# A change to a kernel

A Trainium2 kernel in raw Bass. Each change is traced through the code before it is run; then its result is given, and at the end why.

## The inputs

The reference program's inputs, by name, type and shape:

~~~text
x: float32 [16, 256, 2048]
ctx_4096: float32 [16, 256, 2048]
L0_ffn_W: float32 [2048, 2048]
L0_ffn_b: float32 [2048]
L0_ffn_A: float32 [64, 2048]
L0_ffn_B: float32 [2048, 64]
L0_ffn_gate_w: float32 [4, 2048]
L0_ffn_gate_b: float32 [4]
L1_xattn_conv_w: float32 [1, 2, 7]
L1_xattn_bn_gamma: float32 [1]
L1_xattn_bn_beta: float32 [1]
L1_ffn_router_weight: float32 [64, 2048]
L1_ffn_router_bias: float32 [64]
L1_ffn_expert_bias: float32 [64, 2048]
~~~

## The kernel

This version passes the check below. Parts that the changes do not touch are left out, as marked.

~~~python
import math
import numpy as np
import concourse.bass as bass
from concourse import mybir
from concourse.alu_op_type import AluOpType as ALU
from contextlib import ExitStack
FP32 = mybir.dt.float32
FP16 = mybir.dt.float16
BF16 = mybir.dt.bfloat16
UINT8 = mybir.dt.uint8
ACT = mybir.ActivationFunctionType
AX = mybir.AxisListType
P = 128
# ... lines 14 to 42 left out
def attention_phase(nc, x, ctx, xT, dft, x1, x1_squares, wT, w_rows, w_split, w_sums, w_cols, ctx_pairs, x_first, c_first, ident, vl, v_twice, last_squares, x_in2, c_in2, sums_out):
    NB, L, D = x.shape
    TT = L // P
    CW = 512
    CH = D // CW
    CT = CW // P
    TOPK = int(2 * np.log(L))
    STEPS = 2 * CH
# ... lines 51 to 56 left out
    PIECES = 2
# ... lines 58 to 60 left out
    sb = lambda name, shape, dt=FP32: stack.enter_context(nc.sbuf_tensor(name, shape, dt))
# ... lines 62 to 66 left out
    with stack:
# ... lines 68 to 84 left out
        top = [sb(f"top{i}", [P, CT, 16]) for i in range(2)]
# ... lines 86 to 99 left out
        parts, var = sb("var_parts", [P, TT, PIECES]), sb("var", [P, TT])
# ... lines 101 to 122 left out
        w_scaled, w_hi, w_lo, w_summed, w_sums_out = map(sem, ("w0_scaled", "w0_hi", "w0_lo", "w0_summed", "w0_sums_out"))
# ... lines 124 to 138 left out
        def least(h, n):
            return not isinstance(h, int) or h >= n
# ... lines 141 to 323 left out
        def _(pe):
# ... lines 325 to 329 left out
            def step(it, k):
# ... lines 331 to 362 left out
                if t is not None:
# ... lines 364 to 369 left out
                    for a in range(TT):
                        for j in range(CT):
                            mm = pe.transpose(by[:, a, j * P:(j + 1) * P], wk[s][:, j, a * P:(a + 1) * P], ident[:])
                    mm.then_inc(t_mm, 1)
                if f is not None:
# ... lines 375 to 377 left out
                    for j in range(CT):
                        for a in range(TT):
                            mm = pe.matmul(bx[:, j // 2, (j % 2) * L:(j % 2 + 1) * L], pf[s][:, a, j * P:(j + 1) * P], m_ic[:, a, :], start=a == 0, stop=a == TT - 1)
# ... lines 381 to 392 left out
        def _(act):
# ... lines 394 to 426 left out
            def mean(it, k, a):
# ... lines 428 to 530 left out
        def _(dve):
# ... lines 532 to 559 left out
            def step(it, k):
# ... lines 561 to 617 left out
                if t is not None:
# ... lines 619 to 623 left out
                    dve.tensor_tensor(we[:, 1, :], by[:, 0, :], wb[:], ALU.subtract).then_inc(fold_ok, 1)
                if f is not None:
# ... lines 626 to 628 left out
                    for half in range(2):
                        dve.wait_ge(c_sb, 2 * f + half + 1)
                        for j in (2 * half, 2 * half + 1):
                            dve.max(top[s][:, j, 0:8], co[s][:, j, :]).then_inc(top_a, 1)
# ... lines 633 to 638 left out
                        dve.wait_ge(ze_sum, t)
                    products(by[:], kf[s], pe_, ze_mul)
# ... lines 641 to 647 stand in the diff
    OT = KT
    R = loraT.shape[0]
    OG = w_split.shape[1]
    NG = gateT.shape[1] // KT - R
    GC = R + NG + 2
# ... lines 653 to 655 left out
    QT = T // P
    LAG, RING = 2, 4
    WR, WQ = 8, 4
    CR = 8
    NCH, CK = 4, KT // 4
    GT, GU = 4, 8
# ... lines 662 to 664 left out
    WINDOW = 16
    FRAC = keep / L
# ... lines 667 to 677 left out
    sb = lambda name, shape, dt=FP32: stack.enter_context(nc.sbuf_tensor(name, shape, dt))
    sems = []
    def sem(name):
        sems.append(nc.alloc_semaphore(name))
        return sems[-1]
    with stack:
# ... lines 684 to 687 left out
        ws = [sb(f"wq{i}", [P, KT // WQ, 2, P], FP16) for i in range(WR)]
# ... lines 689 to 691 left out
        top = sb("top2", [P, GU, WINDOW])
        rank, pick, vk = sb("rank", [P, WINDOW]), sb("pick_k", [P, GU, WINDOW]), sb("vk", [P, GU])
# ... lines 694 to 709 left out
        ident = sb("ident2", [P, P])
        ones = sb("ones", [P, P])
# ... lines 712 to 718 left out
        m3 = [sb(f"mean3_{i}", [P, QT]) for i in range(2)]
# ... lines 720 to 724 left out
        sc, nb = sb("sc", [P, QT, NG]), sb("nb", [P, QT, NG])
# ... lines 726 to 730 left out
        ps_t, ps_r, ps_g, ps_b = (stack.enter_context(nc.psum_tensor(n, [P, 512], FP32)) for n in ("ps_t", "ps_r", "ps_g", "ps_b"))
# ... lines 732 to 746 left out
        again = []
# ... lines 748 to 761 left out
        least = lambda i, n: not isinstance(i, int) or i >= n
# ... lines 763 to 870 left out
        def _(pe):
            def setup():
# ... lines 873 to 875 left out
                for k in range(KT):
                    mm = pe.matmul(ps_t[:, 0:GC], ones[:], g32[:, k, :], start=k == 0, stop=k == KT - 1)
# ... lines 878 to 884 left out
            def main(i, o, between={}):
# ... lines 886 to 895 left out
                if o == 0:
# ... lines 897 to 902 left out
                    for k in range(KT):
# ... lines 904 to 908 left out
                        mm = product(k, 0, xl, False)
                        if k % CK == CK - 1:
                            mm.then_inc(w_used, 1)
                else:
                    for k in range(KT):
# ... lines 914 to 917 left out
                        for a, x in ((0, xh), (1, xh), (0, xl)):
                            mm = product(k, a, x, k == 0 and a == 0 and x is xh)
# ... lines 920 to 930 left out
            def gates(i):
# ... lines 932 to 936 left out
                for k in range(KT):
                    for x, g in ((xh, gh), (xh, gl), (xl, gh)):
                        mm = pe.matmul(ps_g[0:GC, :], g[:, k, :], x[:, k, :], start=k == 0 and x is xh and g is gh, stop=k == KT - 1 and x is xl)
                mm.then_inc(g_mm, 1)
            def tokens(i):
# ... lines 942 to 952 left out
                for q in range(QT):
                    mm = pe.matmul(sq2[:, q:q + 1], red2[:, q * P:(q + 1) * P], ones[:, 0:1], start=True, stop=True)
                mm.then_inc(t_mm, 1)
            def rows(src, done):
                for q in range(QT):
                    mm = pe.matmul(ps_r[:, q * P:(q + 1) * P], src[:, q:q + 1].broadcast_to([P, P]), ident[:], start=True, stop=True)
                mm.then_inc(done, 1)
            def corrections(i):
# ... lines 961 to 971 left out
                for q in range(QT):
                    mm = pe.matmul(ps_b[:, q * P:(q + 1) * P], tb[:, q, :], ident16[:], start=True, stop=True)
                mm.then_inc(low_t, 1)
            def stats3(i):
                pe.wait_ge(part_ok, NCH * i)
                pe.wait_ge(r2_ok, i + 1)
                for q in range(QT):
                    mm = pe.matmul(ps_r[:, q:q + 1], red3[:, q * P:(q + 1) * P], ones[:, 0:1], start=True, stop=True)
                mm.then_inc(st3_mm, 1)
            def last_stats3():
# ... lines 982 to 985 left out
                for k in range(CK):
                    pe.wait_ge(sq_ok, NCH * NPAIR - 1 + k + 1)
                    for q in range(QT):
                        mm = pe.matmul(ps_r[:, q:q + 1], sq[:, k, q * P:(q + 1) * P], ones[:, 0:1], start=False, stop=k == CK - 1 and q == QT - 1)
# ... lines 990 to 1021 left out
        def _(act):
# ... lines 1023 to 1080 left out
            def count(i, q, n):
# ... lines 1082 to 1085 left out
                for u in range(GU):
# ... lines 1087 to 1090 left out
                    act.activation(signs[:, u // 2, t] if n == COUNTS - 1 else unused[u % 2][:], ct[k % CR][:, t], ACT.Sign, bias=guess[q % 2][:, u:u + 1], accum_out=above[q % 2][:, u:u + 1]).then_inc(sign_ok, 1)
                if n == COUNTS - 1:
# ... lines 1093 to 1095 left out
                    act.activation(kth[q % 2][:], above[q % 2][:], ACT.Identity, bias=half[:], scale=-0.5).then_inc(fin_ok, 1)
            def store_x(i, s, c):
                k = slice(c * CK, (c + 1) * CK)
                act.wait_ge(xn3_ok, 2 * (NCH * (i - 1) + c + 1))
                act.dma_start(xn3[bass.ds(i - 1, 1), :, k, :].rearrange("a p k t -> p (a k) t"), xr[s][:, k, :]).then_inc(x_out[s][c], 16)
            def store_masks(i, s):
                act.wait_ge(mask_ok, 2 * KT * i)
                act.dma_start(masks[bass.ds(i - 1, 1), :, :, :].rearrange("a p k t -> p (a k) t"), mk[s][:]).then_inc(m_out[s], 16)
# ... lines 1104 to 1110 stand in the diff
                    act.wait_ge(wsum_mm, OT // OG)
                    act.wait_ge(aug_hi, 2)
# ... lines 1113 to 1119 left out
                act.dma_start(xr[1 - s][:, k, :], x1[bass.ds(i + 1, 1), :, k, :].rearrange("a p k t -> p (a k) t")).then_inc(x_in[1 - s][c], 16)
# ... lines 1121 to 1566 left out
def exact_masks_phase(nc, ctx_in_time, xn3, masks, feat, again, keep):
    NPAIR, _, KT, T = ctx_in_time.shape
    L = T // 2
# ... lines 1570 to 1577 left out
    sb = lambda name, shape, dt=FP32: stack.enter_context(nc.sbuf_tensor(name, shape, dt))
    sems = []
    def sem(name):
        sems.append(nc.alloc_semaphore(name))
        return sems[-1]
    with stack:
# ... lines 1584 to 1586 left out
        top = sb("top_e", [P, 8])
        kept, other = sb("kept_e", [P, 2, L]), sb("other_e", [P, 2, L])
        four = sb("four_e", [P, 4, 2])
        set_ok, c_in, x_in, take_ok, mask_ok, stored, feat_ok, tile_ok = map(sem, (
# ... lines 1591 to 1611 left out
        def _(dve):
            dve.wait_ge(set_ok, 1)
            with dve.If(again[1] > 0):
                with dve.Fori(0, NPAIR) as i, dve.Fori(0, KT) as n:
# ... lines 1616 to 1651 left out
                    dve.tensor_tensor(other[:], x2, kept[:], ALU.subtract).then_inc(feat_ok, 1)
# ... lines 1653 to 1657 left out
                    dve.wait_ge(feat_ok, FEATURES * at + 6)
                    dve.tensor_copy(feat[:, :, bass.ds(2 * i, 2), bass.ds(n, 1)].rearrange("p q b k -> p q (b k)"), four[:]).then_inc(tile_ok, 1)
# ... lines 1660 to 1673 stand in the diff
    NH = KT // HK
# ... lines 1675 to 1681 stand in the diff
    sem = lambda name: stack.enter_context(nc.semaphore(name))
    with stack:
# ... lines 1684 to 1686 left out
        gc = [sb(f"gc{i}", [P, CK, T]) for i in range(NCH)]
        sq = [sb(f"sq3_{i}", [P, CK, T]) for i in range(NCH - 1)]
# ... lines 1689 to 1705 stand in the diff
        _, _, NB, J = feat.shape
        G = J // 2
        W = 2 * P
        N = NB * G * W
        TAPS = 7
# ... lines 1711 to 1722 stand in the diff
        back = po[2][:].rearrange("p (c h w) -> p c h w", c=2, h=2)
        raw = rw_ps[:, 0:QT * A].rearrange("p (q e) -> p q e", q=QT)
        x_in = [[sem(f"x3_in{i}_{c}") for c in range(NCH)] for i in range(2)]
# ... lines 1726 to 1734 stand in the diff
             "zrs_ok", "zsc_ok", "zbn_ok", "sig_ok", "back_mm", "a2_ok", "att_ok"))
        block = stack.enter_context(nc.Block())
        def pairs(eng, pair, tail):
            for i in range(NPAIR):
                pair(i, i % 2, i // 2)
            tail()
        is_last = lambda i: isinstance(i, int) and i == NPAIR - 1
        least = lambda i, n: not isinstance(i, int) or i >= n
        @block.sync
        def _(sp):
            def load_masks(i, s):
                sp.dma_start(mk[s][:], masks[bass.ds(i, 1), :, :, :].rearrange("a p k t -> p (a k) t")).then_inc(mk_in[s], 16)
                sp.dma_start(s3[s][:], rows3[1:2, bass.ds(i, 1), :].rearrange("r a t -> r (a t)")).then_inc(s3_in[s], 16)
# ... lines 1748 to 1760 stand in the diff
            def pair(i, s, u):
                load_means(i, s)
# ... lines 1763 to 1781 stand in the diff
                for c in range(NCH):
                    sp.wait_ge(out_ok, KT * (NPAIR - 1) + CK * (c + 1))
                    store(NPAIR - 1, c)
                for c in range(NCH):
                    sp.wait_ge(stored[c], 16 * NPAIR)
# ... lines 1787 to 1791 left out
        def _(pool):
            pool.memset(ones[:], 1.0).then_inc(k_set, 1)
            pool.memset(eps[:], EPS).then_inc(k_set, 1)
            pool.memset(rt[:, :, E:E + 1], 1.0).then_inc(k_set, 1)
# ... lines 1796 to 1808 stand in the diff
                pool.wait_ge(sq_ok, NCH * i + c + 1)
                pool.tensor_tensor(v[:, 0:HK, :], v[:, 0:HK, :], v[:, HK:CK, :], ALU.add).then_inc(half_ok, 1)
# ... lines 1811 to 1819 left out
            def tail():
                for h in range(NH):
                    product(NPAIR, 1, h)
            halve(0, 0)
            halve(0, 1)
# ... lines 1825 to 1831 stand in the diff
                for h in range(2):
                    mm = pe.transpose(yt[:, q, h * P:(h + 1) * P], fy[:, q, h, :, :].rearrange("p b g -> p (b g)"), ident[:])
            mm.then_inc(y_mm, 1)
            pe.wait_ge(y_ok, 1)
# ... lines 1836 to 1842 stand in the diff
            pe.wait_ge(s3_in[0], 16)
            pe.matmul(dev[:], ones[0:1, :], s3[0][:], start=True, stop=True).then_inc(dev_mm, 1)
            pe.wait_ge(sum_ok, 1)
            pe.matmul(tot[:, 0:2], ones[:], zs[:], start=True, stop=True).then_inc(mu_mm, 1)
            pe.wait_ge(zsq_ok, 2)
            pe.matmul(tot[:, 2:4], ones[:], var[:], start=True, stop=True).then_inc(zvar_mm, 1)
            pe.wait_ge(sig_ok, 1)
            for c in range(2):
                for h in range(2):
                    mm = pe.transpose(back[:, c, h, :], z[:, c, h * P:(h + 1) * P], ident[:])
            mm.then_inc(back_mm, 1)
            def deviation(i, s, u):
# ... lines 1855 to 1857 left out
                pe.matmul(dev[:], ones[0:1, :], s3[s][:], start=True, stop=True).then_inc(dev_mm, 1)
            def bias(i, s, u, k):
                if k >= RING:
                    pe.wait_ge(out_ok, KT * (i - 1) + k - RING + 1)
# ... lines 1862 to 1870 stand in the diff
                    pe.wait_ge(lg_ok, i)
                for k in range(c * CK, (c + 1) * CK):
                    pe.matmul(lw[0:A, :], rt[:, k, :], xr[s][:, k, :], start=k == 0, stop=False)
            def squares(i, c):
                pe.wait_ge(half_ok, NCH * i + c + 1)
                for k in range(HK):
                    mm = pe.matmul(lw[0:A, :], rsq[:], sq[c % (NCH - 1)][:, k, :], start=False, stop=c == NCH - 1 and k == HK - 1)
                if c == NCH - 1:
                    mm.then_inc(lg_mm, 1)
# ... lines 1880 to 1900 stand in the diff
                    deviation(i + 1, 1 - s, u + s)
                squares(i, 2)
                biases(6, 7, 8)
                squares(i, 3)
# ... lines 1905 to 1911 stand in the diff
                    mm = pe.transpose(raw[:, q, :], lgs[:, q * P:(q + 1) * P], ident[0:A, 0:A])
                mm.then_inc(tr_mm, 1)
# ... lines 1914 to 1918 left out
            def tail():
                for k in range(KT):
                    bias(NPAIR, 1, NPAIR // 2 - 1, k)
            logits(0, 0, 0)
            logits(0, 0, 1)
            squares(0, 0)
# ... lines 1925 to 1931 stand in the diff
            act.activation(rsum[:], rw_ps[:, 0:E], ACT.Copy).then_inc(rsum_ok, 1)
            for c in range(2):
# ... lines 1934 to 1936 left out
                act.activation(zz, z[:, c, :], ACT.Square, accum_out=var[:, c:c + 1]).then_inc(zsq_ok, 1)
            act.wait_ge(zvar_mm, 1)
            act.activation(rs[:], tot[:, 2:4], ACT.Sqrt, bias=eps[:], scale=1.0 / N).then_inc(zstd_ok, 1)
            act.wait_ge(bn_ok, 4)
            act.activation(z, z, ACT.Sigmoid).then_inc(sig_ok, 1)
            def gates(i, s, c):
                if least(i, 1):
                    act.wait_ge(u_ok, NH * (i - 1) + CH * (c + 1))
                for k in range(c * CK, (c + 1) * CK):
                    for bb in range(2):
                        b = 2 * i + bb
                        t = slice(bb * L, (bb + 1) * L)
                        g = act.activation(gc[c][:, k - c * CK, t], mk[s][:, k, t], ACT.Identity, bias=att[:, 1, k % 2, bass.ds(b, 1), k // 2], scale=att[:, 0, k % 2, bass.ds(b, 1), k // 2])
                g.then_inc(g_ok, 1)
            def squares(i, s, c):
                act.wait_ge(x3_ok, NH * i + CH * (c + 1))
                if c == NCH - 1:
                    act.wait_ge(sq0_mm, i + 1)
                elif least(i, 1):
                    act.wait_ge(lg_mm, i)
                act.activation(sq[c % (NCH - 1)][:], xr[s][:, c * CK:(c + 1) * CK, :], ACT.Square).then_inc(sq_ok, 1)
            def pair(i, s, u):
# ... lines 1959 to 1965 left out
                    gates(i + 1, 1 - s, 1)
                act.wait_ge(lg_mm, i + 1)
# ... lines 1968 to 1973 stand in the diff
                    gates(i + 1, 1 - s, 3)
                act.wait_ge(var_ok, i + 1)
                act.activation(r4[:], r4[:], ACT.Sqrt, bias=eps[:]).then_inc(std_ok, 1)
                act.wait_ge(arg_ok, i + 1)
# ... lines 1978 to 1991 stand in the diff
                gates(0, 0, c)
# ... lines 1993 to 1996 left out
        def _(dve):
            dve.wait_ge(gate_in, 64)
            split = lambda q: feat[:, q, :, :].rearrange("p b (g h) -> p h b g", h=2)
            dve.tensor_copy(fy[:, 0, :, :, :], split(0)).then_inc(fy_ok, 1)
            dve.tensor_scalar(fy[:, 1, :, :, :], split(1), 1.0 / keep, None, ALU.mult).then_inc(fy_ok, 1)
            dve.tensor_copy(fy[:, 2, :, :, :], split(2)).then_inc(fy_ok, 1)
            dve.tensor_tensor(fy[:, 3, :, :, :], split(3), split(1), ALU.subtract).then_inc(fy_ok, 1)
            dve.wait_ge(fy_ok, 4)
            dve.tensor_scalar(fy[:, 3, :, :, :], fy[:, 3, :, :, :], 1.0 / (L - keep), None, ALU.mult).then_inc(fy_ok, 1)
# ... lines 2006 to 2019 left out
            dve.tensor_reduce(zs[:], z, AX.X, ALU.add).then_inc(sum_ok, 1)
            dve.wait_ge(mu_mm, 1)
            dve.tensor_scalar(mu[:], tot[:, 0:2], 1.0 / N, None, ALU.mult).then_inc(mu_ok, 1)
            dve.wait_ge(mu_ok, 1)
            for c in range(2):
                dve.tensor_scalar(z[:, c, :], z[:, c, :], mu[:, c:c + 1], None, ALU.subtract).then_inc(cen_ok, 1)
            dve.wait_ge(zstd_ok, 1)
            dve.reciprocal(rs[:], rs[:]).then_inc(rs_ok, 1)
            dve.wait_ge(rs_ok, 1)
            dve.tensor_scalar(rs[:], rs[:], gm[:], None, ALU.mult).then_inc(sc_ok, 1)
            dve.wait_ge(sc_ok, 1)
            dve.wait_ge(zsq_ok, 2)
            for c in range(2):
                dve.tensor_scalar(z[:, c, :], z[:, c, :], rs[:, c:c + 1], bt[:], ALU.mult, ALU.add).then_inc(bn_ok, 1)
# ... lines 2034 to 2037 left out
            dve.tensor_copy(att[:, 1, :, :, :].rearrange("p h b g -> p h (b g)"), back[:, 1, :, :]).then_inc(a2_ok, 1)
# ... lines 2039 to 2045 stand in the diff
                    dve.wait_ge(g_ok, NCH * i + c + 1)
# ... lines 2047 to 2050 left out
                dve.tensor_tensor(up[:], gc[c][:, h % CH * HK:(h % CH + 1) * HK, :], dev[:].unsqueeze(1).broadcast_to([P, HK, T]), ALU.add).then_inc(u_ok, 1)
                dve.wait_ge(u_ok, NH * i + h + 1)
                if h % CH == 0:
                    dve.wait_ge(x_in[s][c], 16 * (u + 1))
                dve.tensor_tensor(xr[s][:, k, :], up[:], xr[s][:, k, :], ALU.mult).then_inc(x3_ok, 1)
            def output(i, s, k):
                n = KT * (i - 1) + k
# ... lines 2058 to 2064 stand in the diff
                dve.wait_ge(tr_mm, i + 1)
# ... lines 2066 to 2071 stand in the diff
                dve.wait_ge(step_ok, n + 2)
                dve.scalar_tensor_tensor(r4[:], raw[:, :, E + 1], 1.0 / D, msq[:], ALU.mult, ALU.subtract).then_inc(var_ok, 1)
                dve.tensor_tensor(lm[:], bc(mean), row(rsum), ALU.mult).then_inc(step_ok, 1)
                dve.wait_ge(step_ok, n + 3)
                dve.tensor_tensor(lt[:], raw[:, :, 0:E], lm[:], ALU.subtract).then_inc(step_ok, 1)
                if not is_last(i):
                    x3(i + 1, 1 - s, u + s, 2)
                dve.wait_ge(step_ok, n + 4)
                dve.wait_ge(std_ok, i + 1)
                dve.reciprocal(r4[:], r4[:]).then_inc(step_ok, 1)
                dve.wait_ge(step_ok, n + 5)
                dve.tensor_tensor(lt[:], lt[:], bc(r4), ALU.mult).then_inc(step_ok, 1)
                dve.wait_ge(step_ok, n + 6)
                dve.tensor_tensor(lt[:], lt[:], row(rb), ALU.add).then_inc(step_ok, 1)
                dve.wait_ge(step_ok, n + 7)
                dve.tensor_reduce(mx[:], lt[:], AX.X, ALU.max).then_inc(step_ok, 1)
                dve.wait_ge(step_ok, n + 8)
                dve.tensor_tensor(lt[:], lt[:], bc(mx), ALU.subtract).then_inc(arg_ok, 1)
# ... lines 2090 to 2092 left out
                dve.tensor_reduce(mx[:], sc[:], AX.X, ALU.add).then_inc(step_ok, 1)
                dve.wait_ge(step_ok, n + 9)
                dve.reciprocal(mx[:], mx[:]).then_inc(step_ok, 1)
# ... lines 2096 to 2118 stand in the diff
                        for k in tiles:
                            output(i, 1 - s, k)
                def ahead(h):
# ... lines 2122 to 2127 stand in the diff
                x3(i, s, u, 7)
                outputs(3, 4, 5, 6)
# ... lines 2130 to 2138 stand in the diff
                x3(0, 0, 0, h)
            pairs(dve, pair, tail)
def autocorrelation_lora_ffn_channel_attention_experts(nc, t):
    NB, L, D = t["x"].shape
    KEEP = int(np.floor(0.6 * L))
    KEEP += KEEP % 2
    pairs_shape = (NB // 2, P, D // P, 2 * L)
    scratch = lambda name, shape, dt=FP32: nc.dram_tensor(name, shape, dt, kind="Internal").ap()
# ... lines 2147 to 2153 stand in the diff
    stack = ExitStack()
    sb = lambda name, shape, dt=FP32: stack.enter_context(nc.sbuf_tensor(name, shape, dt))
    sem = lambda name: stack.enter_context(nc.semaphore(name))
    with stack:
        feat, bad, flag = sb("feat", [P, 4, NB, D // P]), sb("bad", [P, 1]), sb("flag", [1, 1], mybir.dt.int32)
        att = sb("att", [P, 2, 2, NB, D // P // 2])
        cw, gm, bt, ident = sb("cw", [P, 14]), sb("bn_g", [P, 1]), sb("bn_b", [P, 1]), sb("ident3", [P, P])
        gate_in = sem("kb_in")
        gate_tiles = cw, gm, bt, ident
        x_in = [sem(f"x1_in0_{c}") for c in range(4)]
        c_in = [sem(f"c_in{n}") for n in range(8)]
        sums_out = [sem(f"sums_out{p}") for p in range(2)]
        with nc.sbuf_tensor("x_first", [P, D // P, 2 * L], FP32) as x_first, nc.sbuf_tensor("c_first", [P, 8, 2 * L], FP32) as c_first, \
# ... lines 2167 to 2176 stand in the diff
    fold_e, fold_o, ic, iz = [m.astype(np.float32) for m in dft_constants(L)]
    segments = D // (2 * P)
    order = time_of_column(L)
    to_pairs = lambda v: v.reshape(NB // 2, 2, L, D // P, P).transpose(0, 4, 3, 1, 2).reshape(NB // 2, P, D // P, 2 * L)
    neighbours = np.zeros((P, 2, P), np.float32)
    for row in range(P):
        if row % segments:
# ... lines 2184 to 2193 stand in the diff
        wT=L0_ffn_W.T, w_rows=L0_ffn_W, loraT=L0_ffn_B.T, ffn_b=L0_ffn_b.reshape(D // P, P).T,
        gateT=np.concatenate([L0_ffn_A, L0_ffn_gate_w]).T.reshape(D // P, P, -1).transpose(1, 0, 2).reshape(P, -1), gate_b=L0_ffn_gate_b,
# ... lines 2196 to 2202 stand in the diff
    nc = bacc.Bacc("TRN2", target_bir_lowering=False, num_devices=1)
    arrays = {n: np.ascontiguousarray(a) for n, a in layouts(**{n: np.asarray(a) for n, a in inputs.items()}).items()}
    t = {n: nc.dram_tensor(n, a.shape, FP32, kind="ExternalInput").ap() for n, a in arrays.items()}
    NB, L, D = arrays["x"].shape
    t["out_pairs"] = nc.dram_tensor("out_pairs", (NB // 2, P, D // P, 2 * L), FP32, kind="ExternalOutput").ap()
    autocorrelation_lora_ffn_channel_attention_experts(nc, t)
    r = run_bass_kernel_spmd(nc, [arrays], core_ids=[0])
    out = r.results[0]["out_pairs"].reshape(NB // 2, P, D // P, 2, L)
    in_columns = out.transpose(0, 3, 4, 2, 1).reshape(NB, L, D)
    return np.ascontiguousarray(in_columns[:, np.argsort(time_of_column(L))])
~~~

## The check

Each version is built for the chip and then run in the instruction-level simulator with its race detector on. The run must end, and the outputs must be finite and agree with the reference within bounds. A version can fail by a data race, a semaphore race, a deadlock, NaN or inf, wrong values, a read of memory that it has not written, or a refusal by the build. The simulator fills memory that was never written with NaN and refuses most reads of bytes that still belong to an earlier tile.

## Change 1, to the kernel above

~~~diff
--- before.py
+++ after.py
@@ -641,7 +641,7 @@
             steps(step)
     nc.clear_and_free_semaphores(sems)
     nc.all_engine_barrier()
-def ffn_phase(nc, x1, x1_squares, w_split, w_sums, w_cols, loraT, bias, gateT, gate_b, ctxT, ident_d, xn3, rows3, masks, feat, keep, bad, flag, gate_tiles, gate_in, conv_w, gamma, beta, x_first, c_first, x_in_first, c_in, sums_out):
+def ffn_phase(nc, x1, x1_squares, w_split, w_sums, w_cols, loraT, bias, gateT, gate_b, ctxT, ident_d, xn3, rows3, means3, masks, feat, keep, bad, flag, gate_tiles, gate_in, conv_w, gamma, beta, x_first, c_first, x_in_first, c_in, sums_out):
     NPAIR, _, KT, T = x1.shape
     L = T // 2
     D = KT * P
@@ -1104,7 +1104,7 @@
             def store_rows(i, s):
                 act.wait_ge(std3, i)
                 with nc.allow_non_contiguous_dma(reason="a value per token"):
-                    act.dma_start(rows3[0:1, bass.ds(i - 1, 1), :].rearrange("r a (q p) -> p (r a q)", p=P), m3[s][:]).then_inc(row_out, 16)
+                    act.dma_start(means3[bass.ds(i - 1, 1), :, :].rearrange("a p q -> p (a q)"), m3[s][:]).then_inc(row_out, 16)
                     act.dma_start(rows3[1:2, bass.ds(i - 1, 1), :].rearrange("r a (q p) -> p (r a q)", p=P), s3[:]).then_inc(row_out, 16)
             def load_x1(i, s, u, c):
                 if first(i):
@@ -1660,14 +1660,15 @@
                     dve.wait_ge(tile_ok, at + 1)
     nc.clear_and_free_semaphores(sems)
     nc.all_engine_barrier()
-def gates_and_experts_phase(nc, feat, gate_tiles, gate_in, shift_d, keep, xn3, rows3, masks, att, routerT, router_b, expert_b, tail_rows, out):
+def gates_and_experts_phase(nc, feat, gate_tiles, gate_in, shift_d, keep, xn3, rows3, means3, masks, att, routerT, router_b, expert_b, out):
     NPAIR, _, KT, T = xn3.shape
     L = T // 2
     D = KT * P
     QT = T // P
     E = routerT.shape[1]
     A = E + 2
-    B = A + 1
+    W_UP, B_UP, C_UP = 8192.0, 64.0, 16.0
+    C_ROW, DOWN = W_UP * B_UP / C_UP, 1.0 / (W_UP * B_UP)
     NCH = 4
     CK = KT // NCH
     HK = 2
@@ -1675,7 +1676,7 @@
     CH = CK // HK
     TOP = 8
     RING = 3
-    STEPS = 14 + 2 * QT
+    STEPS = 15 + QT
     stack = ExitStack()
     sb = lambda name, shape, dt=FP32: stack.enter_context(nc.sbuf_tensor(name, shape, dt))
     pb = lambda name, shape: stack.enter_context(nc.psum_tensor(name, shape, FP32))
@@ -1689,17 +1690,19 @@
         ost = [sb(f"ost{i}", [P, CK, T]) for i in range(NCH)]
         rt = sb("rt", [P, KT, A])
         rsq = sb("rsq", [P, A])
-        eb = sb("eb", [B, D])
-        pick = sb("pick", [B, P])
+        e_hi, e_lo = sb("e_hi", [P, D], FP16), sb("e_lo", [A, D], FP16)
         rb, rsum = sb("rb", [P, E]), sb("rsum", [P, E])
         ones, eps = sb("ones3", [P, P]), sb("eps3", [P, 1])
-        lgs, wds = sb("lgs", [A, T]), [sb(f"wds{i}", [B, T]) for i in range(2)]
+        lgs = sb("lgs", [A, T])
+        w_both, w_hi = [sb(f"w_both{i}", [P, T], FP16) for i in range(2)], [sb(f"w_hi{i}", [A, T], FP16) for i in range(2)]
+        m3, cs = [sb(f"m3_{i}", [P, QT]) for i in range(2)], sb("c_sum", [P, QT])
+        c16, ex = sb("c_hi", [P, QT], FP16), sb("c_parts", [P, E + 2 * QT])
         a1 = [sb(f"a1_{i}", [P, T]) for i in range(2)]
         mean, msq, r4 = sb("mean4", [P, QT]), sb("msq4", [P, QT]), sb("r4", [P, QT])
         mx, ws, rw = sb("mx4", [P, QT]), sb("ws4", [P, QT]), sb("rw4", [P, QT])
         lt, sc, lm = sb("lt", [P, QT, E]), sb("sc4", [P, QT, E]), sb("lm", [P, QT, E])
         top = sb("top4", [P, QT, TOP])
-        wd = sb("wd", [P, QT, A])
+        wd = sb("wd", [P, QT, 2, E])
         lw, rw_ps, dev, up = pb("lw", [P, 512]), pb("rw_ps", [P, 512]), pb("dev3", [P, 512]), pb("up", [P, HK, T])
         po = [pb(f"po{i}", [P, T]) for i in range(RING)]
         cw, gm, bt, ident = gate_tiles
@@ -1711,12 +1714,15 @@
         PAD = TAPS // 2
         assert NB * G == P
         flat = lambda v: v[:].rearrange("p k t -> p (k t)")
+        eb = flat(ost[NCH - 1])
+        ex2 = ex[:, E:].rearrange("p (q r) -> p q r", r=2)
+        assert CK * T == D and 2 * E == P
         fy = flat(ost[0])[:, 0:8 * P].rearrange("p (q h b g) -> p q h b g", q=4, h=2, b=NB)
         z = flat(ost[0])[:, 8 * P:8 * P + 2 * W].rearrange("p (c w) -> p c w", c=2)
         zz = flat(ost[0])[:, 8 * P + 2 * W:8 * P + 3 * W]
         shift = flat(ost[2])[:, 0:2 * P].rearrange("p (e w) -> p e w", e=2)
         y = flat(ost[1])[:, 0:4 * (W + 2 * PAD)].rearrange("p (q w) -> p q w", q=4)
-        zs, mu, var, rs = sb("z_sum", [P, 2]), sb("z_mu", [P, 2]), sb("z_var", [P, 2]), sb("z_rs", [P, 2])
+        zs, mu, var, rs = [lm[:, 0, 2 * n:2 * n + 2] for n in range(4)]
         yt = up[:].rearrange("p k (a w) -> p (k a) w", w=W)
         halo = po[0][:, 0:8 * PAD].rearrange("p (e q w) -> p e q w", e=2, q=4)
         tot = po[1][:, 0:4]
@@ -1726,9 +1732,9 @@
         mk_in, s3_in, m3_in = ([sem(f"{n}{i}") for i in range(2)] for n in ("mk3_in", "s3_in", "m3_in"))
         stored = [sem(f"out_stored{i}") for i in range(NCH)]
         (k_in, k_set, rsum_mm, rsum_ok, g_ok, dev_mm, u_ok, x3_ok, sq_ok, half_ok, sq0_mm, lg_mm, lg_ok, tr_mm, step_ok, var_ok, std_ok, arg_ok, exp_ok, wd_ok,
-         wt_mm, wds_ok, ab_mm, a1_ok, prod_ok, bias_mm, out_ok) = map(sem, (
+         wd2_ok, wt_mm, both_ok, low_ok, wds_ok, rw_ok, ex_ok, ex_mm, e_hi_ok, e_lo_ok, ab_mm, a1_ok, prod_ok, bias_mm, out_ok) = map(sem, (
              "k3_in", "k3_set", "rsum_mm", "rsum_ok", "g3_ok", "dev3_mm", "u3_ok", "x3_ok", "sq3_ok", "sq3_half", "sq0_mm", "lg_mm", "lg_ok", "tr_mm", "step_ok", "var4_ok", "std4_ok", "arg_ok", "exp_ok", "wd_ok",
-             "wt3_mm", "wds_ok", "ab_mm", "a1_ok", "prod_ok", "bias_mm", "out_ok"))
+             "wd2_ok", "wt3_mm", "w_both_ok", "w_low_ok", "wds_ok", "rw_ok", "c_parts_ok", "c_parts_mm", "e_hi_ok", "e_lo_ok", "ab_mm", "a1_ok", "prod_ok", "bias_mm", "out_ok"))
         (shift_in, fy_ok, y_mm, y_ok, halo_mm, halo_ok, tap_ok, sum_ok, mu_mm, mu_ok, cen_ok, zsq_ok, zvar_mm, zstd_ok,
          rs_ok, sc_ok, bn_ok, sig_ok, back_mm, a2_ok, att_ok) = map(sem, (
              "shift_in", "fy_ok", "y_mm", "y_ok", "halo_mm", "halo_ok", "tap_ok", "z_sum_ok", "mu_mm", "mu_ok", "cen_ok", "zsq_ok", "zvar_mm", "zstd_ok",
@@ -1748,13 +1754,12 @@
             sp.dma_start(shift, shift_d).then_inc(shift_in, 16)
             sp.dma_start(rt[:, :, 0:E], routerT.rearrange("(k p) e -> p k e", p=P)).then_inc(k_in, 16)
             sp.dma_start(rb[:], router_b.partition_broadcast(P)).then_inc(k_in, 16)
-            sp.dma_start(eb[0:E, :], expert_b).then_inc(k_in, 16)
-            sp.dma_start(eb[E:B, :], tail_rows[:, 0:D]).then_inc(k_in, 16)
-            sp.dma_start(pick[E:B, :], tail_rows[:, D:D + P]).then_inc(k_in, 16)
+            for h in range(2):
+                sp.dma_start(eb[h * E:(h + 1) * E, :], expert_b).then_inc(k_in, 16)
             def store(i, c):
                 sp.dma_start(out[bass.ds(i, 1), :, c * CK:(c + 1) * CK, :].rearrange("a p k t -> p (a k) t"), ost[c][:]).then_inc(stored[c], 16)
             def load_means(i, s):
-                sp.dma_start(wds[s][A:B, :], rows3[0:1, bass.ds(i, 1), :].rearrange("r a t -> r (a t)")).then_inc(m3_in[s], 16)
+                sp.dma_start(m3[s][:], means3[bass.ds(i, 1), :, :].rearrange("a p q -> p (a q)")).then_inc(m3_in[s], 16)
             def load_x(i, s, c):
                 k = slice(c * CK, (c + 1) * CK)
                 sp.dma_start(xr[s][:, k, :], xn3[bass.ds(i, 1), :, k, :].rearrange("a p k t -> p (a k) t")).then_inc(x_in[s][c], 16)
@@ -1763,19 +1768,19 @@
                 if not is_last(i):
                     if least(i, 1):
                         n_gates = counted(sp, NH * i)
-                        sp.wait_ge(k_in, 80)
+                        sp.wait_ge(k_in, 64)
                         sp.wait_ge(u_ok, n_gates)
                     load_masks(i + 1, 1 - s)
                 for c in range(NCH):
                     if not is_last(i):
                         if least(i, 1):
                             n_used = counted(sp, NH * (i - 1) + CH * (c + 1))
-                            sp.wait_ge(k_in, 80)
+                            sp.wait_ge(k_in, 64)
                             sp.wait_ge(prod_ok, n_used)
                         load_x(i + 1, 1 - s, c)
                     if least(i, 1):
                         n_out = counted(sp, KT * (i - 1) + CK * (c + 1))
-                        sp.wait_ge(k_in, 80)
+                        sp.wait_ge(k_in, 64)
                         sp.wait_ge(out_ok, n_out)
                         store(i - 1, c)
             def tail():
@@ -1796,13 +1801,17 @@
             pool.memset(rt[:, :, E + 1:A], 0.0).then_inc(k_set, 1)
             pool.memset(rsq[:, 0:E + 1], 0.0).then_inc(k_set, 1)
             pool.memset(rsq[:, E + 1:A], 1.0).then_inc(k_set, 1)
-            pool.memset(pick[0:E, :], 0.0).then_inc(k_set, 1)
+            pool.memset(ex[:], 0.0).then_inc(k_set, 1)
+            pool.wait_ge(k_set, 7)
+            pool.memset(e_lo[E:A, :], C_ROW).then_inc(k_set, 1)
             def product(i, s, h):
                 c = h // CH
                 if h == 0:
                     pool.wait_ge(a1_ok, i)
                 if h % CH == 0 and least(i, 2):
                     pool.wait_ge(stored[c], 16 * (i - 1))
+                elif h % CH == 0 and c == NCH - 1:
+                    pool.wait_ge(e_lo_ok, 1)
                 pool.tensor_tensor(ost[c][:, h % CH * HK:(h % CH + 1) * HK, :], xr[s][:, h * HK:(h + 1) * HK, :], a1[s][:].unsqueeze(1).broadcast_to([P, HK, T]), ALU.mult).then_inc(prod_ok, 1)
             def halve(i, c):
                 v = sq[c % (NCH - 1)]
@@ -1825,7 +1834,7 @@
             pairs(pool, pair, tail)
         @block.tensor
         def _(pe):
-            pe.wait_ge(k_set, 7)
+            pe.wait_ge(k_set, 8)
             pe.wait_ge(gate_in, 64)
             for q in range(4):
                 pe.wait_ge(fy_ok, 5)
@@ -1836,7 +1845,7 @@
             pe.wait_ge(shift_in, 16)
             pe.matmul(halo[:, 0, :, :], shift[:, 0, :], y[:, :, W:W + PAD], start=True, stop=True)
             pe.matmul(halo[:, 1, :, :], shift[:, 1, :], y[:, :, PAD:2 * PAD], start=True, stop=True).then_inc(halo_mm, 1)
-            pe.wait_ge(k_in, 80)
+            pe.wait_ge(k_in, 64)
             for k in range(KT):
                 mm = pe.matmul(rw_ps[:, 0:E], ones[:], rt[:, k, 0:E], start=k == 0, stop=k == KT - 1)
             mm.then_inc(rsum_mm, 1)
@@ -1862,9 +1871,13 @@
                 elif least(i, 2):
                     pe.wait_ge(out_ok, KT * (i - 1))
                 if k == 0:
-                    pe.wait_ge(wds_ok, i)
-                    pe.wait_ge(m3_in[s], 16 * (u + 1))
-                pe.matmul(po[(KT * s + k) % RING][:], eb[:, k * P:(k + 1) * P], wds[s][:], start=True, stop=True).then_inc(bias_mm, 1)
+                    pe.wait_ge(e_lo_ok, 1)
+                    pe.wait_ge(wds_ok, 2 * i)
+                    pe.wait_ge(low_ok, i)
+                elif k == 1:
+                    pe.wait_ge(a1_ok, i)
+                pe.matmul(po[(KT * s + k) % RING][:], e_hi[:, k * P:(k + 1) * P], w_both[s][:], start=True, stop=False)
+                pe.matmul(po[(KT * s + k) % RING][:], e_lo[:, k * P:(k + 1) * P], w_hi[s][:], start=False, stop=True).then_inc(bias_mm, 1)
             def logits(i, s, c):
                 pe.wait_ge(x3_ok, NH * i + CH * (c + 1))
                 if c == 0 and least(i, 1):
@@ -1880,21 +1893,30 @@
                 elif c == 0:
                     mm.then_inc(sq0_mm, 1)
             def weights(i, s):
-                pe.wait_ge(wd_ok, i + 1)
+                rw_all, parts = po[(KT * s + 1) % RING], po[(KT * s + 2) % RING]
+                if least(i, 1):
+                    pe.wait_ge(out_ok, KT * i)
+                pe.wait_ge(wd2_ok, i + 1)
                 for q in range(QT):
-                    mm = pe.transpose(rw_ps[0:A, q * P:(q + 1) * P], wd[:, q, :], ident[:])
+                    mm = pe.transpose(rw_ps[:, q * P:(q + 1) * P], wd[:, q, :, :].rearrange("p h e -> p (h e)"), ident[:])
                 mm.then_inc(wt_mm, 1)
-                pe.wait_ge(wds_ok, i + 1)
-                pe.matmul(rw_ps[:], pick[0:A, :], wds[s][0:A, :], start=True, stop=True).then_inc(ab_mm, 1)
+                pe.wait_ge(rw_ok, i + 1)
+                for q in range(QT):
+                    mm = pe.matmul(rw_all[:, q * P:(q + 1) * P], rw[:, q:q + 1].broadcast_to([P, P]), ident[:], start=True, stop=True)
+                mm.then_inc(ab_mm, 1)
+                pe.wait_ge(ex_ok, 2 * (i + 1))
+                for q in range(QT):
+                    mm = pe.transpose(parts[0:A, q * P:(q + 1) * P], ex[:, 2 * q:2 * q + A], ident[:])
+                mm.then_inc(ex_mm, 1)
             def pair(i, s, u):
                 earlier = least(i, 1)
                 def biases(*tiles):
                     if earlier:
                         for k in tiles:
                             bias(i, 1 - s, u + s - 1, k)
-                biases(0, 1, 2)
                 squares(i, 1)
                 logits(i, s, 2)
+                biases(0, 1, 2)
                 biases(3, 4, 5)
                 logits(i, s, 3)
                 if not is_last(i):
@@ -1905,7 +1927,7 @@
                 biases(9, 10, 11, 12, 13, 14, 15)
                 pe.wait_ge(lg_ok, i + 1)
                 if earlier:
-                    pe.wait_ge(a1_ok, i)
+                    pe.wait_ge(low_ok, i)
                 else:
                     pe.wait_ge(rsum_ok, 1)
                 for q in range(QT):
@@ -1925,7 +1947,7 @@
             pairs(pe, pair, tail)
         @block.scalar
         def _(act):
-            act.wait_ge(k_set, 7)
+            act.wait_ge(k_set, 8)
             act.wait_ge(y_mm, 1)
             act.activation(y[:, :, PAD:PAD + W], yt, ACT.Copy).then_inc(y_ok, 1)
             act.wait_ge(rsum_mm, 1)
@@ -1968,6 +1990,9 @@
                 if least(i, 1):
                     act.wait_ge(tr_mm, i)
                 act.activation(lgs[:], lw[0:A, :], ACT.Copy).then_inc(lg_ok, 1)
+                if not least(i, 1):
+                    act.wait_ge(k_in, 64)
+                    act.activation(e_hi[:], eb, ACT.Copy, scale=B_UP).then_inc(e_hi_ok, 1)
                 if follows:
                     gates(i + 1, 1 - s, 2)
                     squares(i + 1, 1 - s, 0)
@@ -1978,14 +2003,20 @@
                 act.activation(sc[:], lt[:], ACT.Exp).then_inc(exp_ok, 1)
                 if follows:
                     squares(i + 1, 1 - s, 1)
+                act.wait_ge(wd_ok, QT * (i + 1))
+                act.activation(wd[:, :, 1, :], wd[:, :, 0, :], ACT.Copy).then_inc(wd2_ok, 1)
                 act.wait_ge(wt_mm, i + 1)
                 if least(i, 2):
                     act.wait_ge(bias_mm, KT * (i - 1))
-                act.activation(wds[s][0:A, :], rw_ps[0:A, :], ACT.Copy).then_inc(wds_ok, 1)
+                act.activation(w_both[s][:], rw_ps[:], ACT.Copy, scale=W_UP).then_inc(both_ok, 1)
                 act.wait_ge(ab_mm, i + 1)
                 if least(i, 2):
                     act.wait_ge(prod_ok, NH * (i - 1))
-                act.activation(a1[s][:], rw_ps[:], ACT.Identity, bias=ones[:, 0:1]).then_inc(a1_ok, 1)
+                act.activation(a1[s][:], po[(KT * s + 1) % RING][:], ACT.Identity, bias=ones[:, 0:1]).then_inc(a1_ok, 1)
+                act.wait_ge(both_ok, i + 1)
+                act.activation(w_hi[s][0:E, :], w_both[s][0:E, :], ACT.Copy).then_inc(wds_ok, 1)
+                act.wait_ge(ex_mm, i + 1)
+                act.activation(w_hi[s][E:A, :], po[(KT * s + 2) % RING][E:A, :], ACT.Copy).then_inc(wds_ok, 1)
             act.wait_ge(att_ok, 1)
             act.wait_ge(mk_in[0], 16)
             for c in range(NCH):
@@ -2039,7 +2070,7 @@
             dve.wait_ge(a2_ok, 1)
             dve.tensor_tensor(att[:, 0, :, :, :].rearrange("p h b g -> p h (b g)"), back[:, 0, :, :], att[:, 1, :, :, :].rearrange("p h b g -> p h (b g)"), ALU.subtract).then_inc(att_ok, 1)
             dve.wait_ge(att_ok, 1)
-            dve.wait_ge(k_in, 80)
+            dve.wait_ge(k_in, 64)
             def x3(i, s, u, h):
                 c, k = h // CH, slice(h * HK, (h + 1) * HK)
                 if h % CH == 0:
@@ -2058,7 +2089,10 @@
                 dve.wait_ge(bias_mm, n + 1)
                 dve.wait_ge(prod_ok, NH * (i - 1) + k // HK + 1)
                 o = ost[k // CK][:, k % CK, :]
-                dve.tensor_tensor(o, o, po[(KT * s + k) % RING][:], ALU.add).then_inc(out_ok, 1)
+                dve.scalar_tensor_tensor(o, po[(KT * s + k) % RING][:], DOWN, o, ALU.mult, ALU.add).then_inc(out_ok, 1)
+            def low_weights(i, s):
+                dve.wait_ge(both_ok, i)
+                dve.scalar_tensor_tensor(w_both[s][E:P, :], rw_ps[E:P, :], W_UP, w_both[s][E:P, :], ALU.mult, ALU.subtract).then_inc(low_ok, 1)
             def routing(i, s, u):
                 bc = lambda m: m[:].unsqueeze(2).broadcast_to([P, QT, E])
                 row = lambda m: m[:].unsqueeze(1).broadcast_to([P, QT, E])
@@ -2066,6 +2100,8 @@
                 n = STEPS * i
                 if least(i, 1):
                     dve.wait_ge(wt_mm, i)
+                    dve.wait_ge(ab_mm, i)
+                    dve.wait_ge(ex_mm, i)
                 dve.tensor_scalar(mean[:], raw[:, :, E], 1.0 / D, None, ALU.mult).then_inc(step_ok, 1)
                 dve.wait_ge(step_ok, n + 1)
                 dve.tensor_tensor(msq[:], mean[:], mean[:], ALU.mult).then_inc(step_ok, 1)
@@ -2096,23 +2132,28 @@
                 dve.wait_ge(step_ok, n + 10)
                 dve.tensor_tensor(sc[:], sc[:], bc(mx), ALU.mult).then_inc(step_ok, 1)
                 n_ready = counted(dve, n + 11)
-                dve.wait_ge(k_in, 80)
+                dve.wait_ge(k_in, 64)
                 dve.wait_ge(step_ok, n_ready)
                 for q in range(QT):
                     dve.max(top[:, q, :], sc[:, q, :]).then_inc(step_ok, 1)
                     n_ready = counted(dve, n + 11 + q + 1)
-                    dve.wait_ge(k_in, 80)
+                    dve.wait_ge(k_in, 64)
                     dve.wait_ge(step_ok, n_ready)
                 for q in range(QT):
-                    dve.scalar_tensor_tensor(wd[:, q, 0:E], sc[:, q, :], top[:, q, TOP - 1:TOP], sc[:, q, :], ALU.is_ge, ALU.mult).then_inc(step_ok, 1)
-                    dve.wait_ge(step_ok, n + 11 + QT + q + 1)
+                    dve.scalar_tensor_tensor(wd[:, q, 0, :], sc[:, q, :], top[:, q, TOP - 1:TOP], sc[:, q, :], ALU.is_ge, ALU.mult).then_inc(wd_ok, 1)
                 dve.tensor_reduce(ws[:], top[:], AX.X, ALU.add).then_inc(step_ok, 1)
-                dve.wait_ge(step_ok, n + 12 + 2 * QT)
-                dve.tensor_tensor(rw[:], r4[:], ws[:], ALU.mult).then_inc(step_ok, 1)
-                dve.wait_ge(step_ok, n + 13 + 2 * QT)
-                dve.tensor_copy(wd[:, :, E + 1], rw[:]).then_inc(step_ok, 1)
-                dve.wait_ge(step_ok, n + 14 + 2 * QT)
-                dve.scalar_tensor_tensor(wd[:, :, E], mean[:], -1.0, rw[:], ALU.mult, ALU.mult).then_inc(wd_ok, 1)
+                dve.wait_ge(step_ok, n + 12 + QT)
+                dve.tensor_tensor(rw[:], r4[:], ws[:], ALU.mult).then_inc(rw_ok, 1)
+                dve.wait_ge(rw_ok, i + 1)
+                dve.scalar_tensor_tensor(cs[:], mean[:], -1.0, rw[:], ALU.mult, ALU.mult).then_inc(step_ok, 1)
+                dve.wait_ge(step_ok, n + 13 + QT)
+                dve.wait_ge(m3_in[s], 16 * (u + 1))
+                dve.tensor_tensor(cs[:], cs[:], m3[s][:], ALU.add).then_inc(step_ok, 1)
+                dve.wait_ge(step_ok, n + 14 + QT)
+                dve.tensor_scalar(c16[:], cs[:], C_UP, None, ALU.mult).then_inc(step_ok, 1)
+                dve.wait_ge(step_ok, n + 15 + QT)
+                dve.tensor_copy(ex2[:, :, 0], c16[:]).then_inc(ex_ok, 1)
+                dve.scalar_tensor_tensor(ex2[:, :, 1], cs[:], C_UP, c16[:], ALU.mult, ALU.subtract).then_inc(ex_ok, 1)
             def pair(i, s, u):
                 def outputs(*tiles):
                     if least(i, 1):
@@ -2122,6 +2163,8 @@
                     if not is_last(i):
                         x3(i + 1, 1 - s, u + s, h)
                 x3(i, s, u, 4)
+                if least(i, 1):
+                    low_weights(i, 1 - s)
                 x3(i, s, u, 5)
                 x3(i, s, u, 6)
                 outputs(0, 1, 2)
@@ -2130,9 +2173,13 @@
                 ahead(0)
                 outputs(7, 8, 9)
                 ahead(1)
+                if not least(i, 1):
+                    dve.wait_ge(e_hi_ok, 1)
+                    dve.scalar_tensor_tensor(e_lo[0:E, :], eb[0:E, :], B_UP, e_hi[0:E, :], ALU.mult, ALU.subtract).then_inc(e_lo_ok, 1)
                 outputs(10, 11, 12, 13, 14, 15)
                 routing(i, s, u)
             def tail():
+                low_weights(NPAIR, 1)
                 for k in range(KT):
                     output(NPAIR, 1, k)
             for h in range(4):
@@ -2147,7 +2194,7 @@
     x1, xn3 = scratch("x1_pairs", pairs_shape), scratch("xn3_pairs", pairs_shape)
     x1_squares = scratch("x1_squares", (NB // 2, P, 2 * L))
     masks = scratch("mask_pairs", pairs_shape, UINT8)
-    rows3 = scratch("rows3", (2, NB // 2, 2 * L))
+    rows3, means3 = scratch("rows3", (2, NB // 2, 2 * L)), scratch("means3", (NB // 2, P, 2 * L // P))
     w_split = scratch("w_split", (D // 512, 512 // P, P, D // P, 2, P), FP16)
     w_sums, w_cols = scratch("w_sums", (P, D * D // (P * 512))), scratch("w_cols", (P, D * D // (P * 512)))
     dft = [t[n] for n in ("dft_e", "dft_o", "dft_ic", "dft_iz", "identity")]
@@ -2167,10 +2214,10 @@
                 nc.sbuf_tensor("x1_squares1", [P, L], FP32) as last_squares:
             v_last = [feat[:, 2 * p:2 * p + 2, :, :].rearrange("p q b k -> p (q b k)") for p in range(2)]
             attention_phase(nc, t["x"], t["ctx"], t["xT"], dft, x1, x1_squares, t["wT"], t["w_rows"], w_split, w_sums, w_cols, t["ctx_pairs"], x_first, c_first, ident, v_last, att[:].rearrange("p a h b k -> p (a h b k)"), last_squares, x_in, c_in, sums_out)
-            again = ffn_phase(nc, x1, x1_squares, w_split, w_sums, w_cols, t["loraT"], t["ffn_b"], t["gateT"], t["gate_b"], t["ctx_pairs"], t["identity"], xn3, rows3, masks, feat, KEEP, bad, flag,
+            again = ffn_phase(nc, x1, x1_squares, w_split, w_sums, w_cols, t["loraT"], t["ffn_b"], t["gateT"], t["gate_b"], t["ctx_pairs"], t["identity"], xn3, rows3, means3, masks, feat, KEEP, bad, flag,
                               gate_tiles, gate_in, t["conv_w"], t["bn_gamma"], t["bn_beta"], x_first, c_first, x_in, c_in, sums_out)
         exact_masks_phase(nc, t["ctx_in_time"], xn3, masks, feat, again, KEEP)
-        gates_and_experts_phase(nc, feat, gate_tiles, gate_in, t["neighbours"], KEEP, xn3, rows3, masks, att, t["routerT"], t["router_b"], t["expert_b"], t["tail_rows"], t["out_pairs"])
+        gates_and_experts_phase(nc, feat, gate_tiles, gate_in, t["neighbours"], KEEP, xn3, rows3, means3, masks, att, t["routerT"], t["router_b"], t["expert_b"], t["out_pairs"])
 def layouts(x, ctx_4096, L0_ffn_W, L0_ffn_b, L0_ffn_A, L0_ffn_B, L0_ffn_gate_w, L0_ffn_gate_b, L1_xattn_conv_w, L1_xattn_bn_gamma,
             L1_xattn_bn_beta, L1_ffn_router_weight, L1_ffn_router_bias, L1_ffn_expert_bias):
     NB, L, D = x.shape
@@ -2184,10 +2231,6 @@
             neighbours[row - 1, 0, row] = 1.0
         if row % segments != segments - 1:
             neighbours[row + 1, 1, row] = 1.0
-    tail_rows = np.zeros((3, D + P), np.float32)
-    tail_rows[0, :D] = 1.0
-    tail_rows[1, D:] = 1.0
-    tail_rows[2, :D] = 1.0
     return dict(
         x=np.concatenate([x[:, :L // 2], x[:, :L // 2 - 1:-1]], 1), ctx=np.concatenate([ctx_4096[:, :L // 2], ctx_4096[:, :L // 2 - 1:-1]], 1), xT=x.transpose(0, 2, 1)[:, :, order],
         ctx_pairs=to_pairs(ctx_4096[:, order]), ctx_in_time=to_pairs(ctx_4096),
@@ -2196,7 +2239,7 @@
         conv_w=L1_xattn_conv_w, bn_gamma=L1_xattn_bn_gamma, bn_beta=L1_xattn_bn_beta,
         routerT=L1_ffn_router_weight.T, router_b=L1_ffn_router_bias, expert_b=L1_ffn_expert_bias,
         dft_e=fold_e, dft_o=fold_o, dft_ic=ic, dft_iz=iz,
-        identity=np.eye(P, dtype=np.float32), neighbours=neighbours, tail_rows=tail_rows)
+        identity=np.eye(P, dtype=np.float32), neighbours=neighbours)
 def kernel(**inputs):
     import concourse.bacc as bacc
     from concourse.bass_utils import run_bass_kernel_spmd
~~~

### Trace

1. Hunks in order.
- `ffn_phase` gains `means3`; `store_rows` sends `m3[s]` there instead of to `rows3[0:1]`.
- The last phase drops `tail_rows`, `B`, `pick`, `eb` and `wds`. It gains `e_hi`, `e_lo`, `w_both`, `w_hi`, `m3`, `cs`, `c16`, `ex`. `wd` becomes `[P, QT, 2, E]` and `STEPS` is `15 + QT`.
- `eb` is a view of `ost[3]`; `zs, mu, var, rs` are views of `lm`.
- Eight semaphores are added; `k_in` waits go 80 to 64, `k_set` 7 to 8.
- Pool: memsets of `ex` and `e_lo[E:A]`, and a wait on `e_lo_ok`.
- PE: two FP16 matmuls per bias; `weights` uses two `po` banks; `biases(0, 1, 2)` moves after `logits(i, s, 2)`.
- ACT: `e_hi`, the copy inside `wd`, `w_both`, `a1` from `po`, two writes of `w_hi`.
- DVE: `low_weights`, `e_lo`, a new end of `routing`, scaled `output`.
- Callers and layouts follow.

2. Shapes. `CK * T == D` with CK = D/512 forces T = 512, and the tile lists to 15 give KT = 16. So D = 2048, QT = 4, G = 8, NB = 16, NPAIR = 8, E = 64, A = 66, NH = 8, CH = 2.

3. Is the arithmetic the same? The old result was `x*(1+rw)` plus expert sum, `-mean*rw` and token mean. Now `w_both` rows 0-63 hold fp16(8192w) and rows 64-127 its residual, both against fp16(64e) in `e_hi`. `e_lo` rows 0-63 hold the residual of 64e against `w_hi`, and rows 64-65 hold 8192*64/16 = 32768, inside fp16 range, against 16c split in two. `DOWN` is 1/(8192*64). The missing low-by-low term is tiny, and `rw_all` gives rw[n] on every partition, so `a1` is 1+rw as before.

4. Do the `ex` windows line up? `ex` has 72 columns and `ex2[:, q, r]` is column 64+2q+r. The transpose takes columns 2q to 2q+65, so output rows 64 and 65 are 64+2q and 65+2q. At q = 3 the end is 72 exactly. Rows 0-63 come from memset zeros or earlier parts and nobody reads them. Bounds and initialization both hold.

5. Token means. `store_rows` writes `[P, QT]` and `load_means` reads the same layout, so `cs + m3` agree per token. At i = 0, SP's `load_means` opens its pair without a wait. For i = 2, `m3[0]` is overwritten; SP has by then passed `out_ok` 16 in pair 1, and those outputs used `w_hi`, hence `ex`, hence the `m3[0]` read. The wait `16 * (u + 1)` gives 16, 16, 32, ..., 64. The tail calls of `store_rows` are left out.

6. Space, in bytes, taking the left-out `xr`, `mk`, `s3` as 65536, 16384, 4096 from their use: with `gc` 32768, `sq` 24576, `ost` 32768 that is 176128. `rt`, `rsq` 4488; `e_hi`, `e_lo` 8192; `rb`, `rsum`, `ones`, `eps` 1028; `lgs` 2048; `w_both`, `w_hi` 4096; `m3`, `cs`, `c16`, `ex` 344; `a1` 4096; six small tiles 96; `lt`, `sc`, `lm` 3072; `top` 128; `wd` 2048. The inner sum is 205764; outer tiles add 6728, giving 212492. The Trainium skill's SBUF page gives about 208 KiB usable. That leaves about 340. Rounding small tiles to 32 would cost about 340, nearly all of it. It fits, narrowly. PSUM stays at 3+2+3 = 8 banks.

7. Start counts. `k_in`: router, bias, two halves of `eb`, 64. `k_set`: ones, eps, two of `rt`, two of `rsq`, `ex` make 7, `e_lo` 8. All printed waits match.

8. Can `ost[3]` be overwritten while it is `eb`? The gate aliases use `ost[0..2]` only. ACT reads after `k_in` 64, DVE after `e_hi_ok`, and the first product into `ost[3]` (pair 1, h = 6) waits `e_lo_ok` 1. From pair 2 `stored` governs. Ordered.

9. `lm` views: `zs` to `rs` are used before `att_ok`; the first `lm` write is in `routing(0)`, after DVE's `att_ok` wait and `tr_mm`. The PE reads of `zs` and `var` precede `mu_mm` and `zvar_mm`, which lead to `att_ok`.

10. `step_ok` per pair: through `sc` 11; four maxima 15; `ws` 16; `cs` 17; sum 18; `c16` 19. `STEPS` is 19, and every value is waited before reuse.

11. Do the dropped `wd` waits expose `sc` or `top`? ACT waits `wd_ok` 4(i+1) before its copy, hence before its next `Exp` into `sc`. DVE's next routing waits `wt_mm`, downstream of `wd2_ok`, before new maxima. `rw` and `ex` are guarded by the added `ab_mm` and `ex_mm` waits; `cs` and `c16` follow through `ex_ok`.

12. `po` banks. `weights(0, 0)` writes `po[1]` and `po[2]`, formerly `tot` and `back`; it waits `wd2_ok` 1, after DVE passed `att_ok`. `weights(1, 1)` uses (16+1)%3 = 2 and (16+2)%3 = 0 after `out_ok` 16, when all sixteen outputs have read their banks. The following biases use k = 1 in `rw_all`, guarded by `a1_ok`, and k = 2 in `parts`, guarded by `wds_ok` 2i at k = 0. Pair 7 repeats pair 1.

13. `rw_ps`. ACT reads all of it (`both_ok`), then DVE reads rows 64-127 after `both_ok`, and PE transposes again only after `low_ok` i. No two engines share the bank at once. Weight transposes fill all 128 partitions and 512 columns before either read.

14. `w_both[s]` and `w_hi[s]` are rewritten for i >= 2 after `bias_mm` 16(i-1), covering pair i-2's biases. DVE writes rows 64-127 while ACT reads rows 0-63: disjoint.

15. Could the moved biases block? In pair 1 PE does `squares(1, 1)`, then `logits` waiting `x3_ok` 14. DVE does x3(4), `low_weights` (waits `both_ok` 1, issued by ACT in pair 0), x3(5), giving 14 without PE's biases. Then PE biases 0-2 and DVE x3(6), outputs 0-2. PE bias 3 needs `out_ok` 1, supplied. x3(7) feeds `logits(1, 1, 3)`. At the end, `weights(1)` needs `out_ok` 16, all before routing on DVE. Tail: `low_weights(8, 1)` waits `both_ok` 8, and bias waits `low_ok` 8. Pool's pair body is left out; its wait on `a1_ok` still hangs on work done before it.

16. Pair 0 extras: ACT raises `lg_ok` before `e_hi`, DVE waits `e_hi_ok` after ahead(1), whose gates ACT issued before the `lg_mm` wait. No cycle.

17. Operand rules. FP16 goes to SBUF only. `low_weights` and `output` take one PSUM input each. `e_lo` has two SBUF inputs in quadrant 0. Rows 64-65 start at a quadrant. Matmul pairs are FP16 on both sides and accumulate over one full bank, first with start. GpSimd touches SBUF only.

18. Weighing: no fault found. The riskiest access is PE's reuse of two `po` banks in `weights`, closed by `out_ok`, `a1_ok` and `wds_ok` 2i. The remaining risk is the narrow SBUF margin. The forecast is a pass.

Verdict before the run: it passes the check (chance of passing: 83 in 100).

### Result

The version passed the check. It also gave the right result on a Trainium2 chip.

## Why change 1 passed

A near version failed with a data race:

~~~text
RaceCondition: Serialization hazard (Pool instruction with Q7 core 4 writing SBUF partitions 64-79 then Pool instruction with Q7 core 0 writing SBUF partitions 64-79): the earlier instruction is Pool instruction #1069 and engine Pool is only synchronized with Pool instructions through #1062 when the current instruction issues; two Q7 cores both reading, or both writing, the same 16 SBUF partitions at the same time can corrupt data and hang the Pool engine (seen on trn2 hardware). Make the Pool engine wait for the earlier instruction's completion before it issues the current one.
Earlier instruction:
[cut]
~~~

From that version to this one:

~~~diff
--- before.py
+++ after.py
@@ -1803,4 +1803,5 @@
             pool.memset(rsq[:, E + 1:A], 1.0).then_inc(k_set, 1)
             pool.memset(ex[:], 0.0).then_inc(k_set, 1)
+            pool.wait_ge(k_set, 7)
             pool.memset(e_lo[E:A, :], C_ROW).then_inc(k_set, 1)
             def product(i, s, h):
~~~

The place that could most easily have broken is Pool's setup. `pool.memset(ex[:], 0.0)` starts at partition 0, so Q7 core 4 writes partitions 64-79. The next instruction, `pool.memset(e_lo[E:A, :], C_ROW)`, starts at partition E = 64 (`2 * E == P`), so core 0 serves its rows. The tiles differ, but both cores write in the same group of 16 partitions.

The deciding rule is in the message: two cores both writing the same 16 partitions at once can corrupt data and hang the engine. The GPSIMD page adds that consecutive Pool instructions are no barrier between cores. That page's stated example is a stale read, not this write pair.

`pool.wait_ge(k_set, 7)` keeps it right. Only seven increments precede it: `ones`, `eps`, two on `rt`, two on `rsq`, and `ex`. Reaching 7 therefore means that all seven memsets completed, `ex` included. The near version lacks just this line. Its message names core 4 then core 0 on partitions 64-79, with #1069 not waited for; likely #1069 is the `ex` memset, as #1063 to #1069 are seven instructions.

The next Pool work, `halve(0, 0)`, starts at partition 0 again. It waits `sq_ok`, and ACT begins with `act.wait_ge(k_set, 8)`, so the `e_lo` memset is finished by then.

The trace in hindsight. What decided the forecast was step 18, built on the checks of ordering in steps 8 and 10 to 16. Step 7 counted the seven memsets and the eighth correctly, but only as totals. Neither it nor step 17 ("GpSimd touches SBUF only") asked which Q7 cores serve `ex` and `e_lo[E:A]`, so the risk shown by the near version was never closed. Step 6 rested on left-out allocations of `xr`, `mk` and `s3`; its sum recounts to 212492. Step 15 leaned on Pool's left-out pair body, step 5 on left-out calls of `store_rows`. The pass settles the doubts about space and a hang in the simulator, and the stated chip run gave the right result.

To carry over. When a change adds a Pool instruction whose operand starts at another partition than its Pool neighbour's, count the Q7 cores from each start and check that a wait on the earlier instruction's completion, or an explicit drain, separates them wherever two cores both read, or both write, one group of 16 partitions, even in different tiles.
